# Moving part of the tail (last batch's first expert-row addition and batch 6's gamma/beta step) from the vector queue to the GpSimd queue

A Trainium2 kernel in raw Bass, reviewed for correctness before it was run.

## The reference

~~~python
import numpy as np
import jax
import jax.numpy as jnp
def _softmax(x, axis=-1):
    return jax.nn.softmax(x, axis=axis)
def _gelu(x):
    return jax.nn.gelu(x, approximate=True)
def _silu(x):
    return jax.nn.silu(x)
def _sigmoid(x):
    return jax.nn.sigmoid(x)
def _layernorm(x, axis=-1, eps=1e-05):
    m = jnp.mean(x, axis=axis, keepdims=True)
    v = jnp.var(x, axis=axis, keepdims=True)
    return (x - m) / jnp.sqrt(v + eps)
def _scatter_add(tgt, idx, src, axis=0):
    return tgt.at[idx].add(src)
def _segment_sum(src, seg, n):
    return jax.ops.segment_sum(src, seg, n)
kernel_name = 'mk_sandwich_d1_jaxref_r4_80e32a'
def setup_inputs(seed: int=0):
    np.random.seed(seed)
    _w = jnp.asarray
    def _L0_attn_setup():
        import jax, jax.numpy as jnp
        import numpy as np
        EPS = 1e-06
        def _l2_norm(t):
            inv = 1.0 / jnp.linalg.norm(t, ord=2, axis=-2)
            return t * inv[:, None, :]
        key = jax.random.key(seed)
        ks = jax.random.split(key, 8)
        B, C, D = (16, 512, 256)
        s = 1.0 / np.sqrt(D)
        return {'x': jax.random.normal(ks[0], (B, C, D), dtype=jnp.float32), 'Wq': jax.random.normal(ks[1], (D, D), dtype=jnp.float32) * s, 'bq': jnp.zeros((D,), dtype=jnp.float32), 'Wk': jax.random.normal(ks[2], (D, D), dtype=jnp.float32) * s, 'bk': jnp.zeros((D,), dtype=jnp.float32), 'Wv': jax.random.normal(ks[3], (D, D), dtype=jnp.float32) * s, 'bv': jnp.zeros((D,), dtype=jnp.float32), 'gamma': jax.random.normal(ks[4], (1,), dtype=jnp.float32) * 0.1}
    _L0_attn_in = _L0_attn_setup()
    def _L0_ffn_setup():
        import jax, jax.numpy as jnp
        import numpy as np
        B, S, D, E, H, DO = (4, 512, 256, 8, 1024, 256)
        TOP_K = 2
        LN_EPS = 1e-05
        key = jax.random.key(seed)
        ks = jax.random.split(key, 9)
        s = 0.02
        return {'x': jax.random.normal(ks[0], (B, S, D), dtype=jnp.float32), 'W1': jax.random.normal(ks[1], (E, D, H), dtype=jnp.float32) * s, 'b1': jnp.zeros((E, H), dtype=jnp.float32), 'W2': jax.random.normal(ks[2], (E, H, DO), dtype=jnp.float32) * s, 'b2': jnp.zeros((E, DO), dtype=jnp.float32), 'gate_W': jax.random.normal(ks[3], (D, E), dtype=jnp.float32) * s, 'shared_W': jax.random.normal(ks[4], (D, DO), dtype=jnp.float32) * s, 'shared_b': jnp.zeros((DO,), dtype=jnp.float32), 'gamma': jnp.ones((DO,), dtype=jnp.float32), 'beta': jnp.zeros((DO,), dtype=jnp.float32)}
    _L0_ffn_in = _L0_ffn_setup()
    _d = {'L0_attn_x': _L0_attn_in['x'], 'L0_attn_Wq': _L0_attn_in['Wq'], 'L0_attn_bq': _L0_attn_in['bq'], 'L0_attn_Wk': _L0_attn_in['Wk'], 'L0_attn_bk': _L0_attn_in['bk'], 'L0_attn_Wv': _L0_attn_in['Wv'], 'L0_attn_bv': _L0_attn_in['bv'], 'L0_attn_gamma': _L0_attn_in['gamma'], 'L0_ffn_W1': _L0_ffn_in['W1'], 'L0_ffn_b1': _L0_ffn_in['b1'], 'L0_ffn_W2': _L0_ffn_in['W2'], 'L0_ffn_b2': _L0_ffn_in['b2'], 'L0_ffn_gate_W': _L0_ffn_in['gate_W'], 'L0_ffn_shared_W': _L0_ffn_in['shared_W'], 'L0_ffn_shared_b': _L0_ffn_in['shared_b'], 'L0_ffn_gamma': _L0_ffn_in['gamma'], 'L0_ffn_beta': _L0_ffn_in['beta']}
    _x0 = _d['L0_attn_x']
    _d['L0_attn_x'] = jax.random.normal(jax.random.fold_in(jax.random.key(seed), 1), (8, 512, 256), dtype=_x0.dtype)
    del _x0
    return _d
def reference(L0_attn_x, L0_attn_Wq, L0_attn_bq, L0_attn_Wk, L0_attn_bk, L0_attn_Wv, L0_attn_bv, L0_attn_gamma, L0_ffn_W1, L0_ffn_b1, L0_ffn_W2, L0_ffn_b2, L0_ffn_gate_W, L0_ffn_shared_W, L0_ffn_shared_b, L0_ffn_gamma, L0_ffn_beta):
    def _L0_attn_ref(x, Wq, bq, Wk, bk, Wv, bv, gamma):
        import jax, jax.numpy as jnp
        import numpy as np
        EPS = 1e-06
        def _l2_norm(t):
            inv = 1.0 / jnp.linalg.norm(t, ord=2, axis=-2)
            return t * inv[:, None, :]
        B, C, L = x.shape
        Q = x @ Wq.T + bq
        K = x @ Wk.T + bk
        V = x @ Wv.T + bv
        Q = jnp.transpose(_l2_norm(Q), (0, 2, 1))
        K = _l2_norm(K)
        tailor_sum = 1.0 / (L + jnp.einsum('bnc,bc->bn', Q, jnp.sum(K, axis=-1) + EPS))
        value_sum = jnp.sum(V, axis=-1)[:, :, None]
        matrix = jnp.einsum('bmn,bcn->bmc', K, V)
        matrix_sum = value_sum + jnp.einsum('bnm,bmc->bcn', Q, matrix)
        weight_value = matrix_sum * tailor_sum[:, None, :]
        return x + gamma * weight_value
    def _L0_ffn_ref(x, W1, b1, W2, b2, gate_W, shared_W, shared_b, gamma, beta):
        import jax, jax.numpy as jnp
        import numpy as np
        B, S, D, E, H, DO = (4, 512, 256, 8, 1024, 256)
        TOP_K = 2
        LN_EPS = 1e-05
        d = x.shape[-1]
        flat = x.reshape(-1, d)
        n_exp = gate_W.shape[-1]
        probs = jax.nn.softmax(flat @ gate_W, axis=-1)
        topk_w, topk_idx = jax.lax.top_k(probs, TOP_K)
        topk_w = topk_w / topk_w.sum(axis=-1, keepdims=True)
        combine = (jax.nn.one_hot(topk_idx, n_exp, dtype=flat.dtype) * topk_w[..., None]).sum(axis=1)
        out = 0.5 * jax.nn.gelu(flat @ shared_W + shared_b, approximate=False)
        for e in range(n_exp):
            h = jax.nn.gelu(flat @ W1[e] + b1[e], approximate=False)
            out = out + combine[:, e:e + 1] * (h @ W2[e] + b2[e])
        mean = out.mean(axis=-1, keepdims=True)
        var = ((out - mean) ** 2).mean(axis=-1, keepdims=True)
        out = (out - mean) * jax.lax.rsqrt(var + LN_EPS) * gamma + beta
        return out.reshape(*x.shape[:-1], out.shape[-1])
    x = L0_attn_x
    x = x + _layernorm(_L0_attn_ref(_layernorm(x, axis=-1), L0_attn_Wq, L0_attn_bq, L0_attn_Wk, L0_attn_bk, L0_attn_Wv, L0_attn_bv, L0_attn_gamma), axis=-1)
    x = x + _layernorm(_L0_ffn_ref(_layernorm(x, axis=-1), L0_ffn_W1, L0_ffn_b1, L0_ffn_W2, L0_ffn_b2, L0_ffn_gate_W, L0_ffn_shared_W, L0_ffn_shared_b, L0_ffn_gamma, L0_ffn_beta), axis=-1)
    return x
_drawn_inputs = setup_inputs
def setup_inputs(seed=0):
    import zlib
    import numpy as np
    out = dict(_drawn_inputs(seed))
    spreads = {'L0_attn_bq': (0.0, 2.0),
     'L0_attn_bk': (0.0, 2.0),
     'L0_attn_bv': (0.0, 2.0),
     'L0_ffn_b1': (0.0, 0.1),
     'L0_ffn_b2': (0.0, 0.1),
     'L0_ffn_shared_b': (0.0, 0.1),
     'L0_ffn_gamma': (1.0, 0.2),
     'L0_ffn_beta': (0.0, 0.1)}
    factors = {'L0_attn_Wq': 34.271, 'L0_attn_Wk': 33.859, 'L0_attn_Wv': 36.575}
    for name, (base, spread) in spreads.items():
        noise = np.random.default_rng([zlib.crc32(name.encode()), seed]).standard_normal(out[name].shape)
        drawn = base * np.exp(spread * noise) if base else spread * noise
        out[name] = jnp.asarray(drawn.astype(out[name].dtype))
    for name, factor in factors.items():
        out[name] = (out[name] * factor).astype(out[name].dtype)
    return out
~~~

## The kernel before

This version passed the check below.

Parts that the change does not touch are left out, as marked.

~~~python
from contextlib import ExitStack
import concourse.bass as bass
from concourse import mybir
from concourse.alu_op_type import AluOpType as ALU
ACT = mybir.ActivationFunctionType
AX = mybir.AxisListType
F32 = mybir.dt.float32
F16 = mybir.dt.float16
I32 = mybir.dt.int32
P = 128
EPS_LN = 1e-5
EPS_TAILOR = 1e-6
SX = 2048.0
TOP = 32768.0
ROUTE = 496
PICKS, PLACES = 11, 14
KAPPA = 0.0625
NORMS, TAILOR = 3, 3
SETUP_V = 14
EV_BOUNDS, EV = 4, 9
EXP_MASK = 0x7F800000
EXP_FLIP = float(0x7F000000)
BT = 256
HALVES = BT // P
FIRST = 5
ROWS = 6
INNER_GROUPS = ((0, 20), (20, 28), (28, 30), (30, 32))
OUTER_GROUPS = ((0, 12), (12, 20), (20, 28), (28, 30), (30, 32))
def sandwich(nc, x_in, Wq, bq, Wk, bk, Wv, bv, gam, W1, b1, W2, b2, gate_W, shared_W, shared_b, lng, lnb, out):
    B, C, D = x_in.shape
    E, _, H = W1.shape
    T = C // P
    NF = D // P
    NH = H // P
    TOK = B * C
    NG = TOK // P
    NB = 2 * TOK // BT + E - 1
    PAIRS = 2 * TOK
    RB = TOK // BT
    SLOTS = (E * RB + NB - 2 * TOK // BT) * BT
    PAD_COLS = SLOTS // P
    KEPT = 7
    LENT = 4
    EARLY = -(-(2 * C * FIRST - E * (BT - 1)) // BT)
    LATER = NB - EARLY
    RING = B // 2
    SEGS = (B - FIRST + 1) * E
    WE = 2 * NF * H + 2 * NH * D
    DE = D + E
    TURN = list(range(KEPT, E)) + list(range(KEPT))
    AWAY = E - KEPT
    SECOND = (1, 3, 5)
    def dram(name, shape, dt):
        return nc.dram_tensor(name, shape, dt).ap()
# ... lines 55 to 60 left out
    with ctx:
        def sb(name, shape, dt):
            return ctx.enter_context(nc.sbuf_tensor(name, shape, dt))
        def sem(name):
            return ctx.enter_context(nc.semaphore(name))
        W = sb("W", [P, E * WE], F16)
        X = sb("X", [P, NG, D], F32)
        stage = sb("stage", [P, 4096], F32)
        zone = sb("zone", [P, 4096], F32)
        b2b = sb("b2b", [P, E * D], F32)
        lngb = sb("lngb", [P, 2, D], F32)
        ident = sb("ident", [P, P], F16)
        upper = sb("upper", [P, P], F16)
# ... lines 74 to 78 left out
        etot = counts[:, (T + 1) * E:(T + 1) * E + 3]
        block_at = sb("block_at", [P, NB + 1], I32)
        b1T = sb("b1T", [P, E * NH], F32)
        eps = sb("eps", [P, 3], F32)
# ... lines 83 to 110 left out
        pay = sb("pay", [P, B, T, 2, 4], I32)[:, :, :, :, :]
        ej_i = sb("ej_i", [P, NB + 1], I32)
        tb = sb("tb", [P, ROWS, HALVES, 4], I32)
        gone = sb("gone", [P, E], F32)[:, :]
# ... lines 115 to 179 left out
        logit = u[:, :, D:DE]
        ident2 = lngb[:, :, :]
        routing_buf = Carver([(zone, 4096 - ROUTE, 4096)])
        match = routing_buf([P, T, E], F32)
# ... lines 184 to 191 left out
        place_of = routing_buf([P, E], F32)
        block_no = routing_buf([P, NB], F32)
        over = routing_buf([P, NB], F32)
        nblk = routing_buf([P, E], F32)
        nblk_i = routing_buf([P, E], I32)
# ... lines 197 to 213 left out
        banks = ctx.enter_context(nc.psum_tensor("banks", [P, 8 * 512], F32))
        PS = [banks[:, i * 512:(i + 1) * 512] for i in range(8)]
        GRAM_PS, TURN_PS, SMALL_PS, COS_PS = PS[0], PS[1], PS[2], PS[5]
        AWQ_PS = PS[3].rearrange("p (f d) -> p f d", f=NF)
        AWK_PS = PS[4].rearrange("p (f d) -> p f d", f=NF)
        MIX_PS = banks[:, 3 * 512:5 * 512].rearrange("p (f n) -> p f n", f=NF)
        Z_PS = banks[:, 6 * 512:8 * 512].rearrange("p (t d) -> p t d", t=T)
        SHARED_PS = [PS[0], PS[1]]
        NORM_AT, COUNT_AT, EXPERT_AT = 0, 8, 8 + (T + 1) * E
# ... lines 223 to 229 left out
        rows_in = [sem(f"rows_in{k}") for k in range(ROWS)]
        y_stored = [sem(f"y_stored{k}") for k in range(2)]
        y_ps = sem("y_ps")
        tail_in = [sem(f"tail_in{b}") for b in range(B - 1)]
        u_in = sem("u_in")
        final_in = sem("final_in")
        out_added = sem("out_added")
        final_sum = sem("final_sum")
        u_gelu = sem("u_gelu")
        stored = sem("stored")
        xf_low_ready = sem("xf_low_ready")
# ... lines 241 to 243 left out
        y_ready = sem("y_ready")
        tail_gamma = sem("tail_gamma")
        tail_beta = sem("tail_beta")
        last_normed = sem("last_normed")
        w1_low = sem("w1_low")
# ... lines 249 to 261 left out
        tail_shift = sem("tail_shift")
        tail_normed = sem("tail_normed")
        last_dev = sem("last_dev")
        last_factor = sem("last_factor")
# ... lines 266 to 392 left out
        b2e = zone[:, 0:E * D]
        ub = [X[:, b * T:(b + 1) * T, :] for b in range(RING)]
        ub += [b2b[:, k * T * D:(k + 1) * T * D].rearrange("p (t d) -> p t d", d=D) for k in range(2)]
        ub += [zone[:, E * D + k * T * D:E * D + (k + 1) * T * D].rearrange("p (t d) -> p t d", d=D) for k in range(2)]
        last_y = [stage[:, k * T * D:(k + 1) * T * D].rearrange("p (t d) -> p t d", d=D) for k in range(2)]
        last_x = stage[:, 2 * T * D:3 * T * D].rearrange("p (t d) -> p t d", d=D)
        paid = pay.rearrange("p b t k c -> p (b t k c)").bitcast(F32)
# ... lines 400 to 405 left out
        LATE_PS = PS[7]
# ... lines 407 to 416 left out
        def result_bank(j, h):
            return LATE_PS if j == NB - 1 and h == 1 else PS[5 + j % 2]
        def count_bank(b):
            return SMALL_PS if b + 2 < B else LATE_PS
# ... lines 421 to 425 left out
        LEAVE = (1, 0, 3, 2)
# ... lines 427 to 438 left out
        def _(sp):
# ... lines 440 to 470 left out
            with nc.allow_non_contiguous_dma(reason="512 single words, once"):
# ... lines 472 to 481 left out
                sp.dma_start(gate_n, gate_W.rearrange("(j p) i -> p j i", p=P)).then_inc(weights_in, 16)
                sp.dma_start(sbias, shared_b.unsqueeze(0)).then_inc(weights_in, 16)
                sp.dma_start(b1_n, b1.rearrange("e (j p) -> (e j) p", p=P)).then_inc(weights_in, 16)
            load_w2(0)
# ... lines 486 to 515 left out
            def load_rows(j):
                at0 = sp.value_load(block_at[0:1, j:j + 1], min_val=0, max_val=SLOTS // BT - 1)
                if j >= ROWS:
                    sp.wait_ge(y_stored[j % 2], 16 * HALVES * ((j - ROWS) // 2 + 1))
                sp.dma_start(tb[:, j % ROWS, :, :], tv[bass.ds(at0, 1)].squeeze(0)).then_inc(rows_in[j % ROWS], 16)
            store_x1(B - 2)
# ... lines 522 to 527 left out
            sp.wait_ge(norms_ps, B)
            sp.wait_ge(cosines_ps, B)
            sp.wait_ge(q_norms, NF * B)
            for i in range(AWAY):
                sp.dma_start(W[:, (KEPT + i) * WE:(KEPT + i + 1) * WE], away[i]).then_inc(back, 16)
            store_xf(B - 2)
            for j in range(2, ROWS):
                load_rows(j)
            store_u(B - 2)
            store_x1(B - 1)
            store_xf(B - 1)
            sp.wait_ge(mixT_ready, B)
            sp.dma_start(lngb[:, 0, :], lng.partition_broadcast(P)).then_inc(tail_rows_in, 16)
            sp.dma_start(lngb[:, 1, :], lnb.partition_broadcast(P)).then_inc(tail_rows_in, 16)
            sp.wait_ge(xf_turned, 2 * B)
            sp.wait_ge(xf_stored, 16 * B)
            sp.dma_start(b2e, b2.rearrange("e d -> (e d)").partition_broadcast(P)).then_inc(b2_in, 16)
            store_u(B - 1)
            ubv = u_rows.rearrange("(b p t) d -> b p (t d)", p=P, t=T)
            yv = y_rows[0:PAIRS, :].rearrange("(k b p t) d -> k b p (t d)", k=2, p=P, t=T)
            def fetch_u(b):
                sp.wait_ge(u_stored, 16 * B)
                sp.wait_ge(gap_ready, B)
                sp.wait_ge(x1_stored, 16 * B)
                sp.wait_ge(xf_ready, T * B)
                sp.wait_ge(u_in, 16 * b)
                if b >= RING + 2:
                    sp.wait_ge(blocks_ready, 3)
                sp.dma_start(ub[b].rearrange("p t d -> p (t d)"), ubv[b]).then_inc(u_in, 16)
            for j in range(ROWS, NB):
                if j == EARLY:
                    sp.wait_ge(blocks_ready, 2)
                    sp.wait_ge(table_rest, 16 * 2 * T * (B - FIRST))
                load_rows(j)
                n = j - ROWS - 5
                if 0 <= n < 2 * B and n % 2 == 0:
                    fetch_u(n // 2)
            sp.wait_ge(y_ps, HALVES * (NB - 1))
            sp.dma_start(last_x.rearrange("p t d -> p (t d)"), outrows[B - 1]).then_inc(final_in, 16)
            sp.wait_ge(y_stored[0], 16 * HALVES * ((NB + 1) // 2))
            sp.wait_ge(y_stored[1], 16 * HALVES * (NB // 2))
            for k in range(2):
                sp.dma_start(last_y[k].rearrange("p t d -> p (t d)"), yv[k, B - 1]).then_inc(final_in, 16)
            for k in range(2):
                sp.wait_ge(final_sum, 5 + k)
                sp.dma_start(out[B - 1].rearrange("(p t) d -> p t d", t=T)[:, 2 * k:2 * k + 2, :],
                             ub[B - 1][:, 2 * k:2 * k + 2, :]).then_inc(stored, 16)
            sp.wait_ge(stored, 16 * 2)
            sp.wait_ge(out_added, 16 * (B - 1))
        @block.gpsimd
        def _(g):
            g.memset(eps[:, 0:1], EPS_LN / SX / SX).then_inc(consts_set, 1)
            g.memset(eps[:, 2:3], EPS_LN).then_inc(consts_set, 1)
            g.memset(eps[:, 1:2], 4 * EPS_LN).then_inc(consts_set, 1)
            g.memset(ident32, 0.0).then_inc(identity_set, 1)
            g.memset(ones32[:, :], 1.0).then_inc(consts_set, 1)
            g.memset(ssq[:, :], 0.0).then_inc(consts_set, 1)
            g.wait_ge(identity_set, 1)
            g.affine_select(out=ident32, in_=ident32, compare_op=ALU.not_equal, fill=1.0, base=0,
                            pattern=[[-1, P]], channel_multiplier=1).then_inc(identity_set, 1)
            g.memset(wv1[:, :, D:D + 1], 1.0).then_inc(consts_set, 1)
            g.memset(ident2, 0.0).then_inc(wide_set, 1)
            g.memset(ident[:, :], 0.0).then_inc(ident16_set, 1)
            g.memset(upper[:, :], 1.0).then_inc(upper_set, 1)
            g.memset(ones16[:, :], 1.0).then_inc(units_set, 1)
            g.memset(row2048, SX).then_inc(units_set, 1)
            g.memset(srow, 0.0).then_inc(units_set, 1)
            g.wait_ge(wide_set, 1)
            g.affine_select(out=ident2, in_=ident2, compare_op=ALU.not_equal, fill=1.0, base=0,
                            pattern=[[P, NF], [-1, D]], channel_multiplier=1).then_inc(wide_set, 1)
            g.wait_ge(ident16_set, 1)
            g.affine_select(out=ident[:, :], in_=ident[:, :], compare_op=ALU.not_equal, fill=1.0, base=0,
                            pattern=[[-1, P]], channel_multiplier=1).then_inc(ident16_set, 1)
            g.wait_ge(upper_set, 1)
            g.affine_select(out=upper[:, :], in_=upper[:, :], compare_op=ALU.is_gt, fill=0.0, base=0,
                            pattern=[[1, P]], channel_multiplier=-1).then_inc(upper_set, 1)
            g.iota(tinit[:, :, 0:4], [[0, PAD_COLS], [0, 4]], base=0, channel_multiplier=0).then_inc(padding_set, 1)
            g.wait_ge(padding_set, 1)
            g.iota(tinit[:, :, 1], [[1, PAD_COLS]], base=PAIRS, channel_multiplier=PAD_COLS).then_inc(padding_set, 1)
            g.iota(below, [[0, T], [1, E]], base=-E, channel_multiplier=0, allow_small_or_imprecise_dtypes=True).then_inc(routing_consts, 1)
            g.iota(first_slot, [[TOK, E]], base=0, channel_multiplier=0, allow_small_or_imprecise_dtypes=True).then_inc(block_consts, 1)
            g.iota(block_no, [[1, NB]], base=0, channel_multiplier=0, allow_small_or_imprecise_dtypes=True).then_inc(block_consts, 1)
            g.memset(one8, 1.0).then_inc(block_consts, 1)
            g.memset(gone, 0.0).then_inc(block_consts, 1)
            g.iota(place_of, [[TOK, E]], base=0, channel_multiplier=0, allow_small_or_imprecise_dtypes=True).then_inc(routing_consts, 1)
            g.iota(pay[:, :, :, :, 0], [[C, B], [1, T], [0, 2]], base=0, channel_multiplier=T).then_inc(routing_consts, 1)
            g.iota(pay[:, :, :, :, 1], [[C, B], [1, T], [TOK, 2]], base=0, channel_multiplier=T).then_inc(routing_consts, 1)
            g.iota(pay[:, :, :, :, 3], [[0, B], [0, T], [0, 2]], base=0, channel_multiplier=0).then_inc(routing_consts, 1)
            def over_experts(link, out, src, op):
                link(g.tensor_tensor(four, src[:, :, 0:4], src[:, :, 4:8], op))
                link(g.tensor_tensor(two, four[:, :, 0:2], four[:, :, 2:4], op))
                link(g.tensor_tensor(out, two[:, :, 0], two[:, :, 1], op))
            def place(b):
# ... lines 621 to 625 left out
                link = chain(g, placed, PLACES * b)
                link(g.tensor_tensor(rank, counts[:, 0:T * E].rearrange("p (t e) -> p t e", e=E), place_of.unsqueeze(1).broadcast_to([P, T, E]), ALU.add))
                link(g.tensor_tensor(place_of, place_of, counts[:, T * E:(T + 1) * E], ALU.add))
                for k in range(2):
# ... lines 630 to 656 left out
            def scatter(j):
                if j < NB - 1:
                    g.wait_ge(y_ready, HALVES * (j + 1))
                    settle(g)
                for h in range(HALVES):
                    if j == NB - 1:
                        g.wait_ge(y_ready, HALVES * j + h + 1)
                        settle(g)
                    g.indirect_dma_start(out=y_rows, out_offset=bass.IndirectOffsetOnAxis(ap=tb[:, j % ROWS, h, 1:2], axis=0),
                                         in_=y32[:, j % 2 * HALVES + h, :], in_offset=None).then_inc(y_stored[j % 2], 16)
            g.wait_ge(table_init, 16)
            for b in range(B - 2):
# ... lines 669 to 686 left out
            gather(3)
            yv = y_rows[0:PAIRS, :].rearrange("(k b p t) d -> k b p (t d)", k=2, p=P, t=T)
            def add_rows(b, k):
                if k == 0:
                    done = 4 * (b + 1) + E - 1
                    g.wait_ge(u_gelu, b + 1)
                    g.wait_ge(y_stored[0], 16 * HALVES * ((done + 1) // 2))
                    g.wait_ge(y_stored[1], 16 * HALVES * (done // 2))
                else:
                    g.wait_ge(tail_in[b], 16)
                g.dma_start(ub[b].rearrange("p t d -> p (t d)"), yv[k, b], accum_op=ALU.add).then_inc(tail_in[b], 16)
            def add_out(b):
                g.wait_ge(last_normed, T * (b + 1))
                g.wait_ge(x1_stored, 16 * B)
                g.dma_start(outrows[b], ub[b].rearrange("p t d -> p (t d)"), accum_op=ALU.add).then_inc(out_added, 16)
            for j in range(NB):
                scatter(j)
                if j + 4 < NB:
                    gather(j + 4)
                if j in (3, 6):
                    place(B - 2 + (j - 3) // 3)
                    keep_places(B - 2 + (j - 3) // 3)
                if j in (4, 7):
                    g.wait_ge(placed, PLACES * (B - 1 + (j - 4) // 3))
                    settle(g)
                if j in (4, 5, 7, 8):
                    write_slots(B - 2 + (j - 4) // 3, (j - 4) % 3 * 2)
                    write_slots(B - 2 + (j - 4) // 3, (j - 4) % 3 * 2 + 1)
                if j == 26:
                    for b in range(3):
                        add_rows(b, 0)
                    add_rows(0, 1)
                if j == 27:
                    for b in range(1, 3):
                        add_rows(b, 1)
                    for b in range(3, 5):
                        add_rows(b, 0)
                if j == 28:
                    for b in range(3, 5):
                        add_rows(b, 1)
                if j in (30, 34):
                    add_rows(5 + (j - 30) // 4, 0)
                if j in (31, 35):
                    add_rows(5 + (j - 31) // 4, 1)
                if j == 35:
                    add_out(0)
                if j == 36:
                    add_out(1)
                    add_out(2)
            g.wait_ge(final_in, 16 * 3)
            for b in range(3, B - 1):
                add_out(b)
        @block.tensor
        def _(pe):
            pe.wait_ge(identity_set, 2)
            pe.wait_ge(wqk_shifted, 1)
            for f in range(NF):
                for j in range(2 * NF):
                    mm = pe.transpose(MIX_PS[:, f, j * P:(j + 1) * P], wqk_n[:, (j + NF) % (2 * NF), f * P:(f + 1) * P], ident32)
            mm.then_inc(wqk_turned, 1)
            pe.wait_ge(consts_set, 6)
            def grams(b):
                pe.wait_ge(xs_ready, T * (b + 1))
                pe.wait_ge(gram_ready, b)
                pe.wait_ge(u_ready, past(T * (b - 2)))
                for i in range(NF):
                    for t in range(T):
                        mm = pe.matmul(GRAM_PS[:, i * D:(i + 1) * D], xs[:, t, i * P:(i + 1) * P], xs[:, t, :], start=(t == 0), stop=(t == T - 1))
                mm.then_inc(gram_ps, 1)
            def turn_x(b, f):
                pe.wait_ge(xs_ready, T * (b + 1))
                pe.wait_ge(xT_ready, NF * b + f)
                if f == 0:
                    pe.wait_ge(u_ready, past(T * (b - 2) + 3))
                for t in range(T):
                    mm = pe.transpose(TURN_PS[:, t * P:(t + 1) * P], xs[:, t, f * P:(f + 1) * P], ident32)
                mm.then_inc(x_turned, 1)
            def weigh(b):
                pe.wait_ge(wqkT_ready, 1)
                pe.wait_ge(gram_ready, b + 1)
                pe.wait_ge(mixed, NF * b)
                pe.wait_ge(tailor_steps, TAILOR * b)
                for i in range(NF):
                    for l in range(NF):
                        mm = pe.matmul(AWK_PS[:, i, :], gram[:, l, i * P:(i + 1) * P], wqkT[:, l, D:2 * D], start=(l == 0), stop=(l == NF - 1))
                mm.then_inc(awk_ps, 1)
                for c in range(NF):
                    for l in range(NF):
                        mm = pe.matmul(AWQ_PS[:, c, :], wqkT[:, l, c * P:(c + 1) * P], gram[:, l, :], start=(l == 0), stop=(l == NF - 1))
                mm.then_inc(awq_ps, 1)
            def key_norms(b):
# ... lines 778 to 1004 left out
            shared(B - 1, 3)
            for j in range(3, NB):
                up(j, 0, 4)
                if j == 3:
                    count(B - 2)
                if j == 6:
                    count(B - 1)
                if j + 1 < NB:
                    turn(j + 1)
                down(j - 1, 0)
                if j + 1 < NB:
                    fetch_expert(j + 1)
                down(j - 1, 1)
            down(NB - 1, 0)
            down(NB - 1, 1)
        @block.scalar
        def _(a):
# ... lines 1022 to 1255 left out
            def gelu_shared(b):
                a.wait_ge(u_in, 16 * (b + 1))
                settle(a)
                a.activation(ub[b], ub[b], ACT.Gelu).then_inc(u_gelu, 1)
            def roots(k, n):
                lo, hi = (INNER_GROUPS, OUTER_GROUPS)[k][n]
# ... lines 1262 to 1264 left out
            def inner_norm(b, lo=0, hi=T):
                a.wait_ge(tail_shift, group_of(INNER_GROUPS, b * T + lo) + 1)
                settle(a)
                for t in range(lo, hi):
                    at0 = b * T + t
                    a.activation(ub[b][:, t, :], ub[b][:, t, :], ACT.Identity, bias=shift_i[:, at0:at0 + 1], scale=cft[0][:, at0:at0 + 1]).then_inc(tail_normed, 1)
            def outer_norm(b, lo=0, hi=T):
                a.wait_ge(last_shift, group_of(OUTER_GROUPS, b * T + lo) + 1)
                settle(a)
                for t in range(lo, hi):
                    at0 = b * T + t
                    a.activation(ub[b][:, t, :], ub[b][:, t, :], ACT.Identity, bias=shift_o[:, at0:at0 + 1], scale=cft[1][:, at0:at0 + 1]).then_inc(last_normed, 1)
            spread(1, z_dev, (z_mean, T * B), 2, 1.0)
            spread(2, x1_dev, (x1_mean, T * B), 0, 1.0 / SX / SX)
# ... lines 1279 to 1293 left out
            lean_of(2)
            for j in range(3, NB):
                gelu(j, 0, 4)
                lean_of(j)
# ... lines 1298 to 1337 left out
        def _(v):
# ... lines 1339 to 1424 left out
            def wide(x):
                return x.unsqueeze(2).broadcast_to([P, T, E])
            def pick_experts(b):
                v.wait_ge(u_ready, T * (b + 1))
# ... lines 1429 to 1468 left out
            def block_of(count):
                return block_no[:, 0:count].unsqueeze(2).broadcast_to([P, count, E])
            def first_chosen():
                link = chain(v, block_steps, 0)
# ... lines 1473 to 1483 left out
            def first_blocks():
                link = chain(v, block_steps, 8)
                mine = passed_first
                link(v.tensor_tensor(mine, block_of(EARLY), bend.unsqueeze(1).broadcast_to([P, EARLY, E]), ALU.is_ge))
                link(v.tensor_reduce(over[:, 0:EARLY], mine, AX.X, ALU.add))
                link(v.tensor_scalar(ej_i[:, 0:EARLY], over[:, 0:EARLY], float(E - 1), None, ALU.min))
                link(v.tensor_scalar(nblk, nblk, -1.0, float(RB), ALU.mult, ALU.add))
                link(v.tensor_tensor(mine, mine, nblk.unsqueeze(1).broadcast_to([P, EARLY, E]), ALU.mult))
                link(v.tensor_reduce(over[:, 0:EARLY], mine, AX.X, ALU.add))
                v.tensor_tensor(block_at[:, 0:EARLY], over[:, 0:EARLY], block_no[:, 0:EARLY], ALU.add).then_inc(blocks_ready, 1)
                assert link.count[0] == 6
            def later_of():
                return block_no[:, 0:LATER].unsqueeze(2).broadcast_to([P, LATER, SEGS])
            n_then = B - FIRST + 1
            def later_tops():
                n = n_then
                link = chain(v, block_steps, 14)
                v.wait_ge(first_placed, n)
                link(v.tensor_tensor(tops[:, 1:n + 1, :], place_then, first_slot.unsqueeze(1).broadcast_to([P, n, E]), ALU.subtract))
                link(v.tensor_scalar(tops_i, tops[:, 1:n + 1, :], float(BT - 1), None, ALU.add))
                link(v.tensor_scalar(tops_i, tops_i, BT.bit_length() - 1, None, ALU.arith_shift_right))
# ... lines 1505 to 1510 left out
            def later_leaps():
                n = n_then
                link = chain(v, block_steps, 22)
                link(v.tensor_scalar(home_at, first_slot, 1.0 / BT, None, ALU.mult))
                link(v.tensor_tensor(base[:, 0:SEGS].rearrange("p (c e) -> p c e", e=E), tops[:, 1:n + 1, :], home_at.unsqueeze(1).broadcast_to([P, n, E]), ALU.add))
                link(v.tensor_tensor(base[:, 0:SEGS], base[:, 0:SEGS], ends, ALU.subtract))
                link(v.tensor_scalar(base[:, SEGS:SEGS + 1], ends[:, SEGS - 1:SEGS], -1.0, float(E * RB), ALU.mult, ALU.add))
                link(v.tensor_tensor(leap, base[:, 1:SEGS + 1], base[:, 0:SEGS], ALU.subtract))
                link(v.tensor_tensor(passed_by, later_of(), ends.unsqueeze(1).broadcast_to([P, LATER, SEGS]), ALU.is_ge))
                assert link.count[0] == 6
            def later_sums():
                link = chain(v, block_steps, 28)
                link(v.tensor_tensor(passed_by, passed_by, leap.unsqueeze(1).broadcast_to([P, LATER, SEGS]), ALU.mult))
                link(v.tensor_reduce(over[:, 0:LATER], passed_by, AX.X, ALU.add))
                assert link.count[0] == 2
            def later_blocks():
                link = chain(v, block_steps, 30)
                link(v.tensor_scalar(over[:, 0:LATER], over[:, 0:LATER], base[:, 0:1], None, ALU.add))
                v.tensor_tensor(block_at[:, EARLY:NB], over[:, 0:LATER], block_no[:, 0:LATER], ALU.add).then_inc(blocks_ready, 1)
                assert link.count[0] == 1
            def later_jumps():
# ... lines 1532 to 1535 left out
                link(v.memset(jump[:, SEGS - 1:SEGS], 0.0))
                link(v.tensor_tensor(passed_by, later_of(), ends.unsqueeze(1).broadcast_to([P, LATER, SEGS]), ALU.is_ge))
                assert link.count[0] == 4
            def later_experts():
                link = chain(v, block_steps, 35)
                link(v.tensor_tensor(passed_by, passed_by, jump.unsqueeze(1).broadcast_to([P, LATER, SEGS]), ALU.mult))
                link(v.tensor_reduce(over[:, 0:LATER], passed_by, AX.X, ALU.add))
                v.tensor_copy(ej_i[:, EARLY:NB], over[:, 0:LATER]).then_inc(blocks_ready, 1)
            def step(s):
                entering, mixing, leaving, placing, i = tokens(s + 1), tokens(s), tokens(s - 1), tokens(s - 2), expert(s)
# ... lines 1546 to 1609 left out
            for j, (n, w, need) in enumerate(((2 * NF, wqk_n, (wqk_in, 64)), (NF, wv1[:, :, 0:D], (wv_in, 16)))):
# ... lines 1611 to 1615 left out
                link(v.tensor_scalar(wsum[:, at_], wsum[:, at_], 1.0 / D, None, ALU.mult))
                v.tensor_tensor(w, w, wsum[:, at_].unsqueeze(2).broadcast_to([P, n, D]), ALU.add).then_inc((wqk_shifted, wv_shifted)[j], 1)
                if j == 0:
                    step(-1)
# ... lines 1620 to 1660 left out
            def result(j):
                e = mine[j]
                v.wait_ge(y_ps, HALVES * (j + 1))
                if j >= 2:
                    v.wait_ge(y_stored[j % 2], 16 * HALVES * (j // 2))
                yq = y32[:, j % 2 * HALVES:(j % 2 + 1) * HALVES, :]
                v.scalar_tensor_tensor(yq, PS[5 + j % 2][:, :].rearrange("p (h d) -> p h d", h=HALVES), tab[:, 2, bass.ds(e, 1)],
                                       b2e[:, bass.ds(e * D, D)].unsqueeze(1).broadcast_to([P, HALVES, D]), ALU.mult, ALU.add).then_inc(y_biased, 1)
                v.wait_ge(lean_ready, j + 1)
                v.tensor_scalar(lean[:, j % 2, :], lean[:, j % 2, :], 1.0, None, ALU.add).then_inc(share_ready, 1)
# ... lines 1671 to 1675 left out
            def last_result(h):
                j = NB - 1
                e = mine[j]
                if h == 0:
                    v.wait_ge(lean_ready, j + 1)
                    v.tensor_scalar(lean[:, j % 2, :], lean[:, j % 2, :], 1.0, None, ALU.add).then_inc(share_ready, 1)
                v.wait_ge(y_ps, HALVES * j + h + 1)
                v.wait_ge(y_stored[j % 2], 16 * HALVES * (j // 2))
                o = y32[:, j % 2 * HALVES + h, :]
                v.scalar_tensor_tensor(o, result_bank(j, h)[:, h * D:(h + 1) * D], tab[:, 2, bass.ds(e, 1)], b2e[:, bass.ds(e * D, D)],
# ... lines 1686 to 1689 left out
            def inner_stats(b, lo=0, hi=T):
                if b < B - 1:
                    v.wait_ge(tail_in[b], 16 * 2)
                v.wait_ge(table_rest, 16 * 2 * T * (B - FIRST))
                v.wait_ge(tail_mean, T * b + lo)
                for t in range(lo, hi):
                    v.bn_stats(st[:, 0, t, :], ub[b][:, t, :]).then_inc(tail_stats_t, 1)
                for t in range(lo, hi):
                    v.wait_ge(tail_stats_t, T * b + t + 1)
                    v.bn_aggr(mvt[0][:, b * T + t, :], st[:, 0, t, :]).then_inc(tail_mean, 1)
            def outer_stats(b, lo=0, hi=T):
                v.wait_ge(tail_beta, b + 1 + lo // 2)
                v.wait_ge(last_mean, T * b + lo)
                for t in range(lo, hi):
                    v.bn_stats(st[:, 1, t, :], ub[b][:, t, :]).then_inc(last_stats_t, 1)
                for t in range(lo, hi):
                    v.wait_ge(last_stats_t, T * b + t + 1)
                    v.bn_aggr(mvt[1][:, b * T + t, :], st[:, 1, t, :]).then_inc(last_mean, 1)
            def inner_factors(n):
                lo, hi = INNER_GROUPS[n]
                v.wait_ge(tail_dev, n + 1)
                v.reciprocal(cft[0][:, lo:hi], sdt[0][:, lo:hi]).then_inc(tail_factor, 1)
                v.wait_ge(tail_factor, n + 1)
                v.scalar_tensor_tensor(shift_i[:, lo:hi], mvt[0][:, lo:hi, 0], -1.0, cft[0][:, lo:hi], ALU.mult, ALU.mult).then_inc(tail_shift, 1)
            def gamma_beta(b, lo=0, hi=T):
                v.wait_ge(tail_normed, T * b + hi)
                v.wait_ge(tail_rows_in, 16 * 2)
                o = ub[b][:, lo:hi, :]
                v.tensor_tensor(o, o, lngb[:, 0, :].unsqueeze(1).broadcast_to([P, hi - lo, D]), ALU.mult).then_inc(tail_gamma, 1)
                v.wait_ge(tail_gamma, b + 1 + lo // 2)
                v.tensor_tensor(o, o, lngb[:, 1, :].unsqueeze(1).broadcast_to([P, hi - lo, D]), ALU.add).then_inc(tail_beta, 1)
            def outer_factors(n):
                lo, hi = OUTER_GROUPS[n]
                v.wait_ge(last_dev, n + 1)
                v.reciprocal(cft[1][:, lo:hi], sdt[1][:, lo:hi]).then_inc(last_factor, 1)
                v.wait_ge(last_factor, 2 * n + 1)
                v.scalar_tensor_tensor(shift_o[:, lo:hi], mvt[1][:, lo:hi, 0], -1.0, cft[1][:, lo:hi], ALU.mult, ALU.mult).then_inc(last_factor, 1)
                v.wait_ge(last_factor, 2 * n + 2)
                v.tensor_tensor(shift_o[:, lo:hi], shift_o[:, lo:hi], c2[:, lo:hi], ALU.add).then_inc(last_shift, 1)
            def add_last(lo, hi):
                o = ub[B - 1][:, lo:hi, :]
                for k in range(2):
                    v.tensor_tensor(o, o, last_y[k][:, lo:hi, :], ALU.add).then_inc(final_sum, 1)
                    v.wait_ge(final_sum, lo + k + 1)
            attended(B - 1)
            residual(B - 1)
            turned_block(0)
            x1_stats(B - 1)
            w2_lows(E - 1)
            turned_block(1)
            leave(B - 1)
            split(0, 0, 2)
            xf_low(B - 1)
            split(0, 2, 4)
            xfT_out(B - 1)
            turned_block(2)
            split(1, 0, 4)
            pick_experts(B - 2)
            v.wait_ge(b2_in, 16)
            result(0)
            split(2, 0, 4)
            turned_block(3)
            result(1)
            pick_experts(B - 1)
            for j in range(3, NB):
                split(j, 0, 2)
                if j + 1 < NB:
                    turned_block(j + 1)
                split(j, 2, 4)
                if j == 9:
                    later_tops()
                if j == 10:
                    later_sums()
                if j == 11:
                    later_jumps()
                if 30 <= j < 32:
                    inner_stats(2 * (j - 30) + 1)
                if j == 32:
                    inner_factors(0)
                result(j - 1)
                if j == 9:
                    later_leaps()
                if j == 10:
                    later_blocks()
                if j == 11:
                    later_experts()
                if 29 <= j < 32:
                    inner_stats(2 * (j - 29))
                if 32 <= j < 37:
                    gamma_beta(j - 32)
                    outer_stats(j - 32)
                if j == 35:
                    outer_factors(0)
                if j == 37:
                    inner_stats(5)
                if j == 38:
                    last_result(0)
                    inner_stats(6)
            last_result(1)
            inner_factors(1)
            outer_factors(1)
            gamma_beta(5)
            gamma_beta(6)
            outer_stats(5)
            outer_stats(6)
            outer_factors(2)
            v.wait_ge(final_in, 16 * 3)
            v.wait_ge(u_gelu, B)
            add_last(0, 2)
            inner_stats(7, 0, 2)
            add_last(2, 4)
            inner_stats(7, 2, 4)
            inner_factors(2)
            inner_factors(3)
            gamma_beta(7, 0, 2)
            outer_stats(7, 0, 2)
            gamma_beta(7, 2, 4)
            outer_stats(7, 2, 4)
            outer_factors(3)
            outer_factors(4)
            for k in range(2):
                v.wait_ge(last_normed, T * (B - 1) + 2 * k + 2)
                o = ub[B - 1][:, 2 * k:2 * k + 2, :]
                v.tensor_tensor(o, o, last_x[:, 2 * k:2 * k + 2, :], ALU.add).then_inc(final_sum, 1)
_OUT = ((8, 512, 256), "float32")
_INS = ["L0_attn_x", "L0_attn_Wq", "L0_attn_bq", "L0_attn_Wk", "L0_attn_bk", "L0_attn_Wv", "L0_attn_bv", "L0_attn_gamma",
        "L0_ffn_W1", "L0_ffn_b1", "L0_ffn_W2", "L0_ffn_b2", "L0_ffn_gate_W", "L0_ffn_shared_W", "L0_ffn_shared_b",
        "L0_ffn_gamma", "L0_ffn_beta"]
def kernel(**inputs):
    import numpy as _np
    import concourse.bacc as _bacc
    from concourse import mybir as _mybir
    from concourse.bass_utils import run_bass_kernel_spmd as _run
    nc = _bacc.Bacc("TRN2", target_bir_lowering=False, num_devices=1)
    arrays, args = {}, []
    for name in _INS:
        a = _np.ascontiguousarray(inputs[name])
        arrays[f"in_{name}"] = a
        args.append(nc.dram_tensor(f"in_{name}", a.shape, _mybir.dt.from_np(a.dtype), kind="ExternalInput").ap())
    args.append(nc.dram_tensor("out_0", _OUT[0], _mybir.dt.from_np(_np.dtype(_OUT[1])), kind="ExternalOutput").ap())
    sandwich(nc, *args)
    r = _run(nc, [arrays], core_ids=[0])
    return r.results[0]["out_0"]
~~~

## The change

The change shortens the vector engine's work after the last expert block. The first expert contribution of the last batch is now added by an accumulating DMA issued from GpSimd, so only one row set is staged and added on the vector engine. The gamma and beta steps of batch 6 move to GpSimd, where they can run beside the vector engine's work on batch 5. The thresholds on `final_in`, `final_sum` and `out_added` are renumbered to match.

~~~diff
--- before.py
+++ after.py
@@ -565,16 +565,15 @@
             sp.wait_ge(y_ps, HALVES * (NB - 1))
             sp.dma_start(last_x.rearrange("p t d -> p (t d)"), outrows[B - 1]).then_inc(final_in, 16)
             sp.wait_ge(y_stored[0], 16 * HALVES * ((NB + 1) // 2))
             sp.wait_ge(y_stored[1], 16 * HALVES * (NB // 2))
+            sp.dma_start(last_y[1].rearrange("p t d -> p (t d)"), yv[1, B - 1]).then_inc(final_in, 16)
             for k in range(2):
-                sp.dma_start(last_y[k].rearrange("p t d -> p (t d)"), yv[k, B - 1]).then_inc(final_in, 16)
-            for k in range(2):
-                sp.wait_ge(final_sum, 5 + k)
+                sp.wait_ge(final_sum, 3 + k)
                 sp.dma_start(out[B - 1].rearrange("(p t) d -> p t d", t=T)[:, 2 * k:2 * k + 2, :],
                              ub[B - 1][:, 2 * k:2 * k + 2, :]).then_inc(stored, 16)
             sp.wait_ge(stored, 16 * 2)
-            sp.wait_ge(out_added, 16 * (B - 1))
+            sp.wait_ge(out_added, 16 * B)
         @block.gpsimd
         def _(g):
             g.memset(eps[:, 0:1], EPS_LN / SX / SX).then_inc(consts_set, 1)
             g.memset(eps[:, 2:3], EPS_LN).then_inc(consts_set, 1)
@@ -732,9 +731,19 @@
                     add_out(0)
                 if j == 36:
                     add_out(1)
                     add_out(2)
-            g.wait_ge(final_in, 16 * 3)
+            g.wait_ge(u_gelu, B)
+            g.wait_ge(y_stored[0], 16 * HALVES * ((NB + 1) // 2))
+            g.wait_ge(y_stored[1], 16 * HALVES * (NB // 2))
+            g.dma_start(ub[B - 1].rearrange("p t d -> p (t d)"), yv[0, B - 1], accum_op=ALU.add).then_inc(out_added, 16)
+            g.wait_ge(tail_normed, T * (B - 1))
+            o = ub[B - 2][:, :, :]
+            g.tensor_tensor(o, o, lngb[:, 0, :].unsqueeze(1).broadcast_to([P, T, D]), ALU.mult).then_inc(tail_gamma, 1)
+            g.wait_ge(tail_gamma, B - 1)
+            g.tensor_tensor(o, o, lngb[:, 1, :].unsqueeze(1).broadcast_to([P, T, D]), ALU.add).then_inc(tail_beta, 1)
+            g.wait_ge(out_added, 16 * 4)
+            g.wait_ge(final_in, 16 * 2)
             for b in range(3, B - 1):
                 add_out(b)
         @block.tensor
         def _(pe):
@@ -1727,11 +1736,10 @@
                 v.wait_ge(last_factor, 2 * n + 2)
                 v.tensor_tensor(shift_o[:, lo:hi], shift_o[:, lo:hi], c2[:, lo:hi], ALU.add).then_inc(last_shift, 1)
             def add_last(lo, hi):
                 o = ub[B - 1][:, lo:hi, :]
-                for k in range(2):
-                    v.tensor_tensor(o, o, last_y[k][:, lo:hi, :], ALU.add).then_inc(final_sum, 1)
-                    v.wait_ge(final_sum, lo + k + 1)
+                v.tensor_tensor(o, o, last_y[1][:, lo:hi, :], ALU.add).then_inc(final_sum, 1)
+                v.wait_ge(final_sum, lo // 2 + 1)
             attended(B - 1)
             residual(B - 1)
             turned_block(0)
             x1_stats(B - 1)
@@ -1788,14 +1796,13 @@
             last_result(1)
             inner_factors(1)
             outer_factors(1)
             gamma_beta(5)
-            gamma_beta(6)
             outer_stats(5)
             outer_stats(6)
             outer_factors(2)
-            v.wait_ge(final_in, 16 * 3)
-            v.wait_ge(u_gelu, B)
+            v.wait_ge(final_in, 16 * 2)
+            v.wait_ge(out_added, 16 * 4)
             add_last(0, 2)
             inner_stats(7, 0, 2)
             add_last(2, 4)
             inner_stats(7, 2, 4)
~~~

## The check

The check is the build for the chip, then a run in the instruction-level simulator with its race detector on. The run must end, and the outputs must be finite and agree with the reference within bounds. The ways it can end:

A. it passes
B. a data race: two accesses to the same memory (SBUF, PSUM or DRAM) that nothing orders, a PSUM bank conflict among them
C. a semaphore race: a wait that different increments can meet, or an increment or clear that is not ordered with a wait and can change what the wait sees
D. deadlock or hang: instructions wait on each other for ever, whether the build finds the cycle, the simulator stops, or the run times out
E. NaN or inf turns up in an output or on the way
F. wrong values: finite, but they differ from the reference by more than the check allows
G. a read of memory that was never written or still holds another tile's data, or an access out of bounds
H. the build refuses the kernel: no space, an operand or instruction that the hardware rules do not allow, or a check of the builder such as low-precision accumulation
I. the chip stops the program with an error

## The review, before the run

Sizes: B=8, T=4, D=256, HALVES=2 and NB=39. `ub[6]` is `zone[2048:3072]` and `ub[7]` is `zone[3072:4096]`.

**Renumbered counts**
- `final_in`: `last_x` and `last_y[1]` give 32, and both consumers wait for `16 * 2`. Safe.
- `final_sum`: two `add_last` calls give 1 and 2, met by `lo // 2 + 1`. The closing loop gives 3 and 4, met by `3 + k`. Safe.
- `out_added`: three `add_out` calls plus the new DMA give 64. GpSimd waits for 64 before it issues the next four, so 64 can only mean those four DMAs. The total is 128, which is `16 * B`. Safe.

**Accumulating DMA into `ub[7]`**
- GpSimd waits `u_gelu >= 8`, so the GELU has finished in place.
- It waits for `y_stored` at 32·20 and 32·19, which are all scatters: 20 even blocks and 19 odd ones.
- The vector engine dropped its `u_gelu` wait, but `out_added >= 64` implies it. Safe.

**GpSimd gamma/beta on `ub[6]`**
- `tail_normed >= 28` covers ScalarE's `inner_norm(6)`, the same threshold that `gamma_beta(6)` used.
- GpSimd has no direct wait on `tail_rows_in` for `lngb`. `add_out(0)` already waited for `last_normed >= 4`. That follows `outer_factors(0)` on the vector queue, which follows `gamma_beta(0)` and its `tail_rows_in` wait. Safe.
- The multiply and add are separated by a wait, which GpSimd needs.
- The fp32 SBUF operands and the broadcast match forms already used on this engine, so the build should accept them.

**Deadlock**
- `outer_stats(6)` now waits for GpSimd's beta, and GpSimd waits for `u_gelu >= 8`. A cycle would need the last GELU to sit behind `outer_norm(5)` on ScalarE. The ScalarE tail is not shown. `fetch_u(7)` is issued at j=25, so an early GELU is likely.

**`tail_gamma` and `tail_beta`: least trust**

Before, only the vector queue incremented these, in program order, so each threshold named one instruction. Now two engines increment them.

After batches 0–4 both stand at 5. The vector engine runs `gamma_beta(5)`: it multiplies `ub[5]`, increments `tail_gamma`, and waits `tail_gamma >= 6`. GpSimd multiplies `ub[6]` and increments the same `tail_gamma`.

Nothing orders these two increments. GpSimd's gate is `tail_normed >= 28`. Batches 5 and 6 share inner group `(20, 28)`, so one `tail_shift` increment from `inner_factors(1)` releases both `inner_norm` calls. ScalarE can reach 28 without waiting for `gamma_beta(5)`. The `u_gelu`, `y_stored` and new DMA steps do not depend on it either.

So the move from 5 to 6 can come from GpSimd while the vector multiply of `ub[5]` is still in flight. The vector wait then passes, and the beta add reads `ub[5]` without a completion guarantee. The Trainium skill's VectorE page says program order with its DRAIN does not make a same-engine read-after-write safe, so this wait carries real ordering.

`tail_beta` repeats the fault. `outer_stats(5)` waits `tail_beta >= 6`. GpSimd's beta follows `tail_gamma >= 7`, which implies that the batch-5 multiply is done but not the batch-5 beta add. GpSimd's increment can therefore supply the 6.

The thresholds of 7 are sound, because they need both contributions. Batch 7's increments come only after `outer_stats(6)` has waited for `tail_beta >= 7`.

Simulated timing may give the right order and right values, since GpSimd first waits for the last scatters. The increments still remain unordered with the vector waits at 6, and that is what a race detector checks. Separate semaphores for the GpSimd steps, or a GpSimd wait on `tail_beta >= 6` before its multiply, would cure this.

Chances: A 7%, B 8%, C 78%, D 3%, E 0.5%, F 1.5%, G 0.5%, H 1%, I 0.5%.

Forecast: C

## The result

The version failed with a semaphore race.

~~~text
SemaphoreRace: Pool (I-2125) increments semaphore 135:tail_gamma from 6 to 7 and is not ordered after DVE (I-28123)'s wait for it >= 6, which can be met by DVE (I-28121) (incremented it to 6) and also by this update: on hardware the wait may pass after either.
~~~

## The repair

A later version passed the same check. Against the failing version:

~~~diff
--- before.py
+++ after.py
@@ -730,23 +730,18 @@
                 if j == 35:
                     add_out(0)
                 if j == 36:
                     add_out(1)
                     add_out(2)
             g.wait_ge(u_gelu, B)
             g.wait_ge(y_stored[0], 16 * HALVES * ((NB + 1) // 2))
             g.wait_ge(y_stored[1], 16 * HALVES * (NB // 2))
             g.dma_start(ub[B - 1].rearrange("p t d -> p (t d)"), yv[0, B - 1], accum_op=ALU.add).then_inc(out_added, 16)
-            g.wait_ge(tail_normed, T * (B - 1))
-            o = ub[B - 2][:, :, :]
-            g.tensor_tensor(o, o, lngb[:, 0, :].unsqueeze(1).broadcast_to([P, T, D]), ALU.mult).then_inc(tail_gamma, 1)
-            g.wait_ge(tail_gamma, B - 1)
-            g.tensor_tensor(o, o, lngb[:, 1, :].unsqueeze(1).broadcast_to([P, T, D]), ALU.add).then_inc(tail_beta, 1)
             g.wait_ge(out_added, 16 * 4)
             g.wait_ge(final_in, 16 * 2)
             for b in range(3, B - 1):
                 add_out(b)
         @block.tensor
         def _(pe):
             pe.wait_ge(identity_set, 2)
             pe.wait_ge(wqk_shifted, 1)
             for f in range(NF):
@@ -1791,18 +1786,19 @@
                 if j == 37:
                     inner_stats(5)
                 if j == 38:
                     last_result(0)
                     inner_stats(6)
             last_result(1)
             inner_factors(1)
             outer_factors(1)
             gamma_beta(5)
+            gamma_beta(6)
             outer_stats(5)
             outer_stats(6)
             outer_factors(2)
             v.wait_ge(final_in, 16 * 2)
             v.wait_ge(out_added, 16 * 4)
             add_last(0, 2)
             inner_stats(7, 0, 2)
             add_last(2, 4)
             inner_stats(7, 2, 4)
~~~

## Which parts matter

Each of these was run through the same check:

- only the part of the repair at lines 739 to 743 (from `g.wait_ge(tail_normed, T * (B - 1))`) of the failing version: deadlocked ("DeadlockException: Deadlock detected! / simulate(): machine quiescent with 5 timeline(s) still parked — deadlock: /   core 0 I-2133: parked on SemWait { wait: SyncWait { sync_type: semaphore, id: 137, ant_name: Some("last_normed"), wait_mode: sem_ge_imm, wait_value: Some(24), wait_reg: None }, receive_overhead_ns: 8 }")
- only the part of the repair at lines 1800 to 1800 (from `outer_stats(5)`) of the failing version: failed with a semaphore race, as before

## Why

**The fault.** Before the change, only the vector queue incremented `tail_gamma` and `tail_beta`. Each threshold then named one instruction, because the increments came in queue order. The change moved batch 6's two steps to GpSimd but kept the same two semaphores:

`g.tensor_tensor(o, o, lngb[:, 0, :].unsqueeze(1).broadcast_to([P, T, D]), ALU.mult).then_inc(tail_gamma, 1)`

**The arithmetic.** The trips j = 32 to 36 run `gamma_beta(0)` to `gamma_beta(4)`, so `tail_gamma` stands at 5. After the loop the vector engine runs `gamma_beta(5)`. Its multiply adds one, and then it waits at `v.wait_ge(tail_gamma, b + 1 + lo // 2)`, which is 5 + 1 + 0 = 6.

GpSimd's multiply for batch 6 also adds one. Its gates in the new code are `u_gelu`, the two `y_stored` counts and `g.wait_ge(tail_normed, T * (B - 1))`, which is 28. None of these, as printed, waits for the vector engine to have passed its wait for 6. Batches 5 and 6 share the inner group `(20, 28)`, so `inner_factors(1)` releases the normalisation of both.

In the simulated run the vector multiply (I-28121) took the count to 6 and GpSimd (I-2125) took it to 7. Had GpSimd come first, its increment would have made the 6 that I-28123 waits for. The wait would then say nothing about the batch-5 multiply. That is what the message states: the wait for 6 can be met by either update.

**The repair.** It has two parts, and both are needed.

- Removing the five GpSimd lines from `g.wait_ge(tail_normed, T * (B - 1))` takes away the second incrementer. Run alone, this deadlocked. No instruction then applies batch 6's gamma and beta, and `tail_beta` stops at 6.
- Restoring `gamma_beta(6)` after `gamma_beta(5)` supplies the seventh increment of each semaphore. Run alone, it still failed with a semaphore race, because GpSimd still incremented `tail_gamma`.

**The deadlock in code order.** On the vector queue, `outer_stats(6)` waits for `tail_beta` to reach 7, and it stands before `outer_factors(2)`. That call produces the shift for outer group `(20, 28)`, which `outer_norm(5)` needs. On the GpSimd queue, `add_out(5)` waits for `last_normed` to reach T·6 = 24, the value in the message. So `add_out(5)` waits on `outer_norm(5)`, which waits on `outer_factors(2)`, which sits behind the parked `outer_stats(6)`. The message prints only the `last_normed` timeline, so the other parked ones are read from the code.

**Cure or silence.** The repair is a cure. `tail_gamma` and `tail_beta` again have one incrementing queue each, and every printed wait on them again names one instruction. It also gives up the offload of batch 6. The rest of the change stayed in the version that passed: the accumulating DMA into `ub[B - 1]`, the renumbered `final_in`, `final_sum` and `out_added` waits, and the single addition in `add_last`.

**Not settled.** `tail_beta` has the same shape: `outer_stats(5)` waits for 6 and GpSimd's beta step could supply it. The printed message names `tail_gamma` alone, so no printed run reports it. Keeping the offload with two semaphores of its own for GpSimd is not run. It would need `outer_stats(6)` to wait on the new beta semaphore, and batch 7's waits on `tail_gamma` and `tail_beta` lowered by one, because the vector queue alone would bring each of them to 7 and 8 there, not 8 and 9.

## On a chip

Harm is possible but not shown: if GpSimd's multiply finished first, the vector wait for 6 would pass early and the beta add on `ub[5]` would follow the multiply with no completion guarantee. The Trainium skill's page "VectorE: DVE Perf Modes" says queue order and the DRAIN do not make a same-engine read-after-write safe, though its measured cases are not this full-tile pair. In the simulated run the vector multiply came first, and GpSimd's gates on the last scatters make the bad order look unlikely.

## The review in hindsight

The review forecast C and named the semaphore, the threshold and both engines. The deciding step was to ask who could supply each count: "So the move from 5 to 6 can come from GpSimd while the vector multiply of `ub[5]` is still in flight." The message confirms this, and it confirms that simulated timing gave the harmless order.

One claim held but could not be read off the printed code alone. "ScalarE can reach 28 without waiting for `gamma_beta(5)`" depends on ScalarE's tail order, which is left out. The shared group `(20, 28)` makes it plausible, and the message agrees that the two are unordered.

The deadlock doubt about `u_gelu` was left open. The message closes it for this run, because GpSimd's multiply stands behind that wait and did execute.

## What to carry to other kernels

When work moves to another engine, list every semaphore the moved instructions increment. For each wait on it, check whether the new engine could supply the awaited count before the instruction the wait was meant for. A threshold below the sum of the increments that may land before the wait passes, when they come from two engines, nothing orders them and the wait can be met by either, is a semaphore race even when the simulated order is right. When moved work is taken out again, check that some engine still supplies every count: removing the GpSimd steps alone turned the race into a deadlock.
